# A change to a kernel

A Trainium2 kernel in raw Bass. Each change is traced through the code before it is run; then its result is given, and at the end why.

## The inputs

From the reference program:

~~~python
kernel_name = 'mk_recurrent_d2_jaxref_r8_1112e0'
~~~

The reference program's inputs, by name, type and shape:

~~~text
L0_attn_x: float32 [16, 256, 128]
L0_attn_W_qkv: float32 [384, 128]
L0_attn_W_out: float32 [128, 128]
L0_attn_b_out: float32 [128]
L0_ffn_gate_w: float32 [128, 8]
L0_ffn_w1: float32 [8, 128, 64]
L0_ffn_b1: float32 [8, 64]
L0_ffn_w2: float32 [8, 64, 128]
L0_ffn_b2: float32 [8, 128]
L1_attn_theta_K: float32 [128, 128]
L1_attn_theta_V: float32 [128, 128]
L1_attn_theta_Q: float32 [128, 128]
L1_attn_W0: float32 [128, 128]
L1_attn_b0: float32 [128]
L1_ffn_Wg: float32 [128, 8]
L1_ffn_W1: float32 [8, 128, 512]
L1_ffn_b1: float32 [8, 512]
L1_ffn_W2: float32 [8, 512, 128]
L1_ffn_b2: float32 [8, 128]
~~~

## The kernel

This version passes the check below. Parts that the changes do not touch are left out, as marked.

~~~python
from contextlib import ExitStack
import concourse.bass as bass
from concourse import mybir
F32 = mybir.dt.float32
BF16 = mybir.dt.bfloat16
I32 = mybir.dt.int32
U32 = mybir.dt.uint32
ALU = mybir.AluOpType
ACT = mybir.ActivationFunctionType
AX = mybir.AxisListType
P = 128
LN_EPS = 1e-5
# ... lines 13 to 26 left out
HALVES = 2
UNIT = HALVES * P
RING = 4
ROW = P + 2
COL_ID, COL_W = P, P + 1
CHOICES = 2
def two_block_kernel(nc, x, W_qkv, W_out, b_out, gate_w, w1_0, b1_0, w2_0, b2_0,
                     theta_K, theta_V, theta_Q, W0, b0, Wg, W1, b1, W2, b2, out):
    seqs, seq_len, D = x.shape
    E = gate_w.shape[1]
    HID0 = E * w1_0.shape[2]
    F = W1.shape[2]
    assert D == P and seq_len == 2 * P
    n_tiles = seqs * seq_len // P
    groups = n_tiles // TILES
    J0 = HID0 // P
# ... lines 43 to 56 stand in the diff
            return ctx.enter_context(nc.sbuf_tensor(name, shape, dt))
        def bank(name):
            return ctx.enter_context(nc.psum_tensor(name, [P, 512], F32))
        def sem(name):
            return ctx.enter_context(nc.semaphore(name))
        x_all = sb("x_all", [P, n_tiles, D])
        w1_all = sb("w1_all", [P, E, F])
        w2_all = sb("w2_all", [P, HT, D])
# ... lines 65 to 69 left out
        nat = sb("nat", [P, 8, P])
# ... lines 71 to 74 left out
        b2_all = sb("b2_all", [P, E, D])
# ... lines 76 to 85 left out
        b1T = sb("b1T", [P, HT + J0])
# ... lines 87 to 94 left out
        expert_of = sb("expert_of", [E, J0, P], BF16)
        before = sb("before", [P, P], BF16)
# ... lines 97 to 103 stand in the diff
        v4 = [sb(f"v4{b}", [P, TILES]) for b in range(2)]
        seed = [sb(f"seed{b}", [P, TILES], I32) for b in range(2)]
# ... lines 106 to 134 left out
        slot = [sb(f"slot_{i}", [P, CHOICES, TILES], U32) for i in range(2)]
        filled = sb("filled", [P, E])
        send = [[sb(f"send{i}_{c}", [P, TILES, ROW]) for c in range(CHOICES)] for i in range(2)]
        cnt_f = sb("cnt_f", [1, E])
# ... lines 139 to 145 stand in the diff
        nT = [sb(f"nT_{i}", [P, TILES, P]) for i in range(2)]
        qkT = [sb(f"qkT_{i}", [P, TILES, P]) for i in range(2)]
# ... lines 148 to 154 left out
        s1 = sb("s1", [P, n_tiles, D])
        ring = sb("ring", [P, RING, HALVES, ROW])
# ... lines 157 to 165 stand in the diff
        res_c = [w1_all[:, :, :].rearrange("p e (a d) -> p (e a) d", d=D), w2_all[:, :, :]]
        psA = [bank(f"psA{i}") for i in range(2)]
# ... lines 168 to 176 stand in the diff
        w_small = sem("w_small")
        w_l0 = sem("w_l0")
        w_l1 = sem("w_l1")
        consts = sem("consts")
        pool_order = sem("pool_order")
        prep_ps = sem("prep_ps")
        prep_sb = sem("prep_sb")
        prep_dve = sem("prep_dve")
        count_order = sem("count_order")
# ... lines 186 to 203 stand in the diff
            "kT_ps", "kT_ready", "qT_ps", "qT_ready", "n_ps", "n_ready", "qk_ps", "qk_ready",
            "cross_ps", "cross_ready", "res_ps", "res_ready",
            "qk_raw", "cross_raw", "res_raw", "s1_raw",
# ... lines 207 to 212 left out
            "u1_ps", "u1_ready", "res2_ps", "res2_ready", "u2_ps", "u2_ready", "o_ps",
            "s1_ready",
# ... lines 215 to 230 stand in the diff
        assert J0 == 4 and JOINS_C == 3 and LEVELS == 7
        PERIOD = (
            "C kT", "C landed", "C qT", "D half4", "A ln0", "B hid0 0", "C gram_q", "D join4",
            "A xt0", "C sel1", "C resid", "B hid0 1", "D half5", "C gram_n", "A lg0", "D join5",
            "B hid0 2", "A k", "C gram_x", "A sel0", "D turn", "B hid0 3", "C half1", "D half6",
# ... lines 236 to 242 stand in the diff
                    if stage in stages:
                        work(step, p - LAG[stage] if LAG[stage] else p, (par + LAG[stage]) % 2)
            period(0, 0, "A")
            period(1, 1, "AB")
            period(2, 0, "ABC")
            with eng.Fori(3, groups - 1, 2) as p:
                period(p, 1)
# ... lines 250 to 262 stand in the diff
            half = groups // 2
            sp.dma_start(x_all[:, 0:TILES, :], x_rows[:, 0:TILES, :]).then_inc(x_in[0], 16)
            for n, w in ((NAT_Q, W_qkv[0:D, :]), (NAT_K, W_qkv[D:2 * D, :]),
                         (NAT_V, W_qkv[2 * D:3 * D, :]), (NAT_OUT, W_out),
                         (NAT_TK, theta_K), (NAT_TV, theta_V), (NAT_TQ, theta_Q), (NAT_W0, W0)):
                sp.dma_start(nat[:, n, :], w).then_inc(w_small, 16)
            sp.dma_start(w1_l0[:, :, :], w1_0.rearrange("e d h -> d e h")).then_inc(w_l0, 16)
            sp.dma_start(w2_l0[:, :, :], w2_0.rearrange("e h d -> (e h) d")
                         .rearrange("(j p) d -> p j d", p=P)).then_inc(w_l0, 16)
            sp.dma_start(x_all[:, TILES:, :], x_rows[:, TILES:, :]).then_inc(x_in[1], 16)
# ... lines 273 to 302 stand in the diff
                    sp.dma_start(res_c[c][:, g * TILES:(g + 1) * TILES, :],
                                 results[at:at + GW, :].rearrange("(t p) d -> p t d", p=P)
                                 ).then_inc(res_in[g], 16)
            for g in range(groups):
                sp.wait_ge(S["x2_ready"], g + 1)
                sp.dma_start(out_rows[:, g * TILES:(g + 1) * TILES, :],
                             x_all[:, g * TILES:(g + 1) * TILES, :]).then_inc(S["x_out"], 16)
            sp.wait_ge(S["x_out"], 16 * groups)
        @block.gpsimd
        def _(pool):
            done = [0]
            def ordered(ins):
                ins.then_inc(pool_order, 1)
# ... lines 316 to 318 left out
            pool.affine_select(out=ident[:, :], in_=ident[:, :], compare_op=ALU.not_equal, fill=1.0,
                               base=0, pattern=[[-1, P]], channel_multiplier=1).then_inc(consts, 1)
            pool.memset(ones_row[:, :], 1.0)
            pool.memset(v0[:, :, D:D + 1], 1.0)
            for e in range(E):
                pool.memset(rank_w[:, :, e:e + 1], float(E - e))
            pool.memset(mask_x[:, 0::2, :], -RATE)
            pool.memset(mask_x[:, 1::2, :], 1.0)
            for e in range(E):
# ... lines 328 to 334 stand in the diff
            pool.memset(mask_q[:, :], 1.0)
            pool.memset(mask_lv[:, :, :], 0.0)
            ordered(pool.memset(expert_of[:, :, :], 0.0))
            pool.affine_select(out=mask_n[:, :], in_=mask_n[:, :], compare_op=ALU.is_gt, fill=0.0,
                               base=0, pattern=[[1, P]], channel_multiplier=-1)
            pool.affine_select(out=mask_q[:, :], in_=mask_q[:, :], compare_op=ALU.is_ge, fill=0.0,
# ... lines 341 to 349 stand in the diff
            for lv in range(LEVELS):
                b = 1 << lv
                odd = mask_lv[:, lv, :].rearrange("p (n a b) -> p n a b", a=2, b=b)[:, :, 1, :]
                ordered(pool.memset(odd, 1.0))
                ordered(pool.affine_select(out=odd, in_=odd, compare_op=ALU.is_ge, fill=0.0, base=0,
                                           pattern=[[-2 * b, P // (2 * b)], [0, b]],
                                           channel_multiplier=1))
                last = pool.affine_select(out=odd, in_=odd, compare_op=ALU.is_ge, fill=0.0,
                                          base=b - 1, pattern=[[2 * b, P // (2 * b)], [0, b]],
# ... lines 359 to 365 stand in the diff
                        wait_on(pool, n, g + 1)
                    pool.sem_inc(apart, 1)
                def four(m):
                    return m.unsqueeze(1).broadcast_to([P, TILES, P])
# ... lines 370 to 373 left out
                elif step == "landed" and not (isinstance(g, int) and g == 0):
                    pool.wait_ge(S["rows_sent"], g * GROUP_SENDS)
                    pool.sem_inc(S["rows_landed"], 1)
                elif step == "gram_q":
                    ready("qk_raw")
                    pool.tensor_tensor(qkT[par][:, :, :], raw[0][:, :, :], four(mask_q[:, :]),
                                       ALU.mult).then_inc(S["qk_ready"], 1)
                elif step == "gram_x":
                    ready("cross_raw")
                    pool.tensor_tensor(crossT[par][:, :, :], raw[1][:, :, :], mask_x[:, :, :],
                                       ALU.mult).then_inc(S["cross_ready"], 1)
                elif step == "resid":
                    ready("res_raw")
                    pool.tensor_tensor(res[par][:, :, :], res[par][:, :, :], four(cb0[:, :]),
                                       ALU.subtract).then_inc(S["res_ready"], 1)
                elif step == "rank":
                    ready("xn1_ready")
                    for c in range(CHOICES):
                        last = pool.tensor_copy(send[par][c][:, :, COL_ID:COL_ID + 1].bitcast(I32),
# ... lines 393 to 398 stand in the diff
                            pool.indirect_dma_start(
                                routed[:, :], bass.IndirectOffsetOnAxis(ap=slot[par][:, c, t:t + 1], axis=0),
                                send[par][c][:, t, :], None).then_inc(S["rows_sent"], 16)
                elif step == "att":
                    ready("s0_raw")
                    pool.tensor_tensor(s0[par][:, :, :], s0[par][:, :, :], four(bias_rows[:, 0, :]),
                                       ALU.add).then_inc(S["s0_ready"], 1)
                elif step == "out":
# ... lines 407 to 425 stand in the diff
                    pool.wait_ge(S["x2_ready"], g - 1)
                pool.wait_ge(S["s1_ready"], groups)
                pool.tensor_tensor(mix2[g % 2][:, :, :], s1[:, g * TILES:(g + 1) * TILES, :],
                                   res_c[0][:, g * TILES:(g + 1) * TILES, :],
                                   ALU.mult).then_inc(S["mix_ready"], 1)
# ... lines 431 to 442 left out
        def _(pe):
            mm = nc.tensor.matmul
            tr = nc.tensor.transpose
            pe.wait_ge(consts, 2)
# ... lines 447 to 454 left out
            mm(psB[0][:, 0:2 * D], ones_row[:, :], rows[:, :], start=True, stop=True).then_inc(prep_ps, 1)
# ... lines 456 to 459 left out
            mm(psB[1][:, 0:P], nat[:, NAT_V, :], woutT[:, :], start=True, stop=True)
            mm(psB[1][:, P:2 * P], nat[:, NAT_TK, :], w0T[:, :], start=True, stop=True)
# ... lines 462 to 467 stand in the diff
                def ready(name, per=1, k=1):
                    wait_on(pe, name, g * per + k)
                h, xT0, xT = g, xnT0[par], xnT1[par]
                if step == "xt0":
                    ready("xn0_ready")
                    wait_on(pe, "s0_raw", g)
# ... lines 474 to 493 left out
                elif step == "q":
                    ready("k0_ready")
                    mm(psA[0][:, :], wqT[:, :], xT0[:, :], start=True, stop=True).then_inc(S["q0_ps"], 1)
# ... lines 497 to 597 left out
                elif step.startswith("join"):
# ... lines 599 to 602 left out
                    if lv == JOINS_C + 1:
                        wait_on(pe, "s1_raw", g)
# ... lines 605 to 634 left out
                elif step == "out":
                    ready("u2_ready")
                    ready("qk_ready")
                    for t in range(TILES):
                        o = psD[1][:, col(t)]
                        mm(o, xT[:, col(t)], m_out[:, :], start=True, stop=False)
                        if t % 2:
# ... lines 642 to 672 stand in the diff
            f = nc.scalar.activation
# ... lines 674 to 680 left out
            f(b1T[:, :], psA[1][:, 3 * P:3 * P + HT + J0], ACT.Copy).then_inc(prep_sb, 1)
# ... lines 682 to 687 left out
            for n in range(2):
# ... lines 689 to 694 stand in the diff
                def ready(name, per=1, k=1):
                    wait_on(act, name, g * per + k)
                if step == "xt0":
                    ready("xt0_ps")
                    f(xnT0[par][:, :], psA[0][:, :], ACT.Copy).then_inc(S["xt0_ready"], 1)
                elif step == "v":
                    ready("v0_ps")
                    f(v0[:, :, 0:D], tiles(psA[1]), ACT.Copy).then_inc(S["v0_ready"], 1)
                elif step == "kv":
                    ready("kv0_ps")
                    f(kv0[:, :, :], psA[1][:, :].rearrange("p (s d) -> p s d", s=2)[:, :, 0:D + 1],
                      ACT.Copy).then_inc(S["kv0_ready"], 1)
# ... lines 707 to 711 left out
                elif step == "selT":
                    ready("selT_ps")
                    f(selT[par][:, :], psA[0][0:E, :], ACT.Copy)
                    f(selT_b[par][:, :], psA[0][0:E, :], ACT.Copy).then_inc(S["selTb_ready"], 1)
                elif step == "att":
# ... lines 717 to 720 left out
                    last.then_inc(S["s0_raw"], 1)
                elif step.startswith("hid0"):
                    j = int(step[4:])
                    ready("hid0_ps", J0, j + 1)
                    f(h0T[:, j, :], psB[0][:, :], ACT.Gelu,
                      bias=b1T[:, HT + j:HT + j + 1]).then_inc(S["gelu0_ready"], 1)
# ... lines 727 to 735 left out
                elif step == "xt1":
                    ready("xt1_ps")
                    f(xnT1[par][:, :], psB[1][:, :], ACT.Copy).then_inc(S["xt1_ready"], 1)
                elif step == "kT":
                    ready("kT_ps")
                    f(kT[:, :], psC[0][:, :], ACT.Copy).then_inc(S["kT_ready"], 1)
                elif step == "qT":
                    ready("qT_ps")
                    f(qT[:, :], psC[1][:, :], ACT.Copy).then_inc(S["qT_ready"], 1)
                elif step == "gram_q":
                    ready("one_ready")
                    ready("qk_ps")
                    f(raw[0][:, :, :], tiles(psC[1]), ACT.Copy, bias=1.0).then_inc(S["qk_raw"], 1)
                elif step == "gram_x":
                    ready("cross_ps")
                    f(raw[1][:, :, :], tiles(psC[0]), ACT.Copy, bias=1.0).then_inc(S["cross_raw"], 1)
                elif step == "resid":
                    ready("res_ps")
                    f(res[par][:, :, :], tiles(psC[1]), ACT.Copy).then_inc(S["res_raw"], 1)
                elif step.startswith("half"):
# ... lines 756 to 758 left out
                    f(pn[c][:, :, :], tiles((psC, psD)[c][0]), ACT.Copy).then_inc(S[f"p{lv}_ready"], 1)
# ... lines 760 to 767 left out
                    f(upd[:, 1::2, :], tiles(psD[0])[:, 0:2, :], ACT.Copy).then_inc(S["u2_ready"], 1)
                elif step == "out":
                    ready("o_ps")
# ... lines 771 to 790 stand in the diff
                    act.wait_ge(S["x2_ready"], g - 1)
                f(th1[g % 2][:, :, :], res_c[0][:, g * TILES:(g + 1) * TILES, :], ACT.Tanh,
                  scale=0.5).then_inc(S["silu1_ready"], 1)
        @block.vector
# ... lines 795 to 800 stand in the diff
                    dve.wait_ge(S[s], value)
                dve.sem_inc(apart, 1)
            dve.wait_ge(prep_dve, 1)
            v.tensor_tensor(m_res[:, :], tvT[:, :], psB[1][:, P:2 * P], ALU.subtract).then_inc(prep_dve, 1)
            dve.wait_ge(prep_dve, 2)
            v.tensor_scalar(m_res[:, :], m_res[:, :], RATE, None, ALU.mult).then_inc(prep_sb, 1)
# ... lines 807 to 814 stand in the diff
                return ap.unsqueeze(2).broadcast_to([P, TILES, E])
            def layer_norm(b, h, link, to):
# ... lines 817 to 833 left out
                if b == 1:
                    wait_on(dve, "rows_landed", h - 1)
# ... lines 836 to 839 left out
            def shifted(b, ps, link, h):
                G = gates[b]
# ... lines 842 to 844 left out
                v.tensor_tensor(d, lg, bc(G["m4"][:, :]), ALU.subtract).then_inc(S[f"lg{b}_read"], 1)
                wait_on(dve, f"lg{b}_read", h + 1)
                v.tensor_scalar(d, d, EXP_FLOOR, None, ALU.max).then_inc(S[f"d{b}_ready"], 1)
            def two_largest(b, link, h):
                G = gates[b]
                d, tie, first, d2 = (G[n][:, :, :] for n in ("d_lg", "tie", "first", "d2"))
# ... lines 851 to 861 left out
            def softmax(b, link, h):
                G = gates[b]
# ... lines 864 to 871 left out
            def work(step, g, par):
# ... lines 873 to 891 left out
                elif step == "tok0":
                    softmax(0, in_a, g)
                    G = gates[0]
# ... lines 895 to 918 left out
                elif step == "mix0":
# ... lines 920 to 927 left out
                    v.scalar_tensor_tensor(xg, mix[:, :, :], 0.5, xg, ALU.mult,
                                           ALU.add).then_inc(S["x1_ready"], 1)
# ... lines 930 to 939 left out
                elif step == "pw1":
                    softmax(1, in_c, g)
                    G = gates[1]
# ... lines 943 to 950 left out
                    v.tensor_tensor(pw[:, :, :], ex, bc(m4), ALU.mult).then_inc(S["pw_ready"], 1)
                    ready("pw_ready")
                    v.tensor_tensor(pick[:, 0], G["first"][:, :, :], pw[:, :, :], ALU.mult)
# ... lines 954 to 956 left out
                elif step == "rank":
                    G = gates[1]
# ... lines 959 to 964 left out
                    v.tensor_tensor(pick[:, 2], G["first"][:, :, :], place[:, :, :], ALU.mult)
                    in_c(v.tensor_tensor(pick[:, 3], G["tie"][:, :, :], place[:, :, :], ALU.mult))
                    for c in range(CHOICES):
                        last = v.tensor_reduce(slot_f[:, c, :], pick[:, 2 + c], AX.X, ALU.add)
# ... lines 969 to 974 stand in the diff
                                           ALU.add, ALU.mult).then_inc(S["n_ready"], 1)
                    wait_apart(g + 1, "one_ready", "n_ready")
                    v.copy_predicated(xinvT[par][:, :, :], four(mask_lv[:, 0, :].bitcast(I32)),
# ... lines 978 to 990 left out
                elif step == "cross":
                    ready("res2_ps")
                    v.tensor_tensor(res2[:, :, :], tiles(psD[1])[:, 0:2, :], res[par][:, 1::2, :],
# ... lines 994 to 1045 stand in the diff
                dve.wait_ge(S["mix_ready"], g + 1)
                dve.wait_ge(S["silu1_ready"], g + 1)
                v.scalar_tensor_tensor(m, th1[g % 2][:, :, :], 1.0, m, ALU.add,
                                       ALU.mult).then_inc(count_order, 1)
                dve.wait_ge(count_order, counted[0] + g + 1)
                v.scalar_tensor_tensor(x_all[:, ts, :], m, 0.5, x_all[:, ts, :], ALU.mult,
                                       ALU.add).then_inc(S["x2_ready"], 1)
            for g in range(groups):
                ts = slice(g * TILES, (g + 1) * TILES)
                dve.wait_ge(res_in[g], 16 * CHOICES)
                v.tensor_tensor(res_c[0][:, ts, :], res_c[0][:, ts, :], res_c[1][:, ts, :],
                                ALU.add).then_inc(S["sum_ready"], 1)
# ... lines 1058 to 1083 left out
~~~

## The check

Each version is built for the chip and then run in the instruction-level simulator with its race detector on. The run must end, and the outputs must be finite and agree with the reference within bounds. A version can fail by a data race, a semaphore race, a deadlock, NaN or inf, wrong values, a read of memory that it has not written, or a refusal by the build. The simulator fills memory that was never written with NaN and refuses most reads of bytes that still belong to an earlier tile.

## Change 1, to the kernel above

~~~diff
--- before.py
+++ after.py
@@ -43,14 +43,15 @@
     JF = F // P
     HT = E * JF
     tokens = n_tiles * P
-    REGION = tokens + UNIT
+    REGION = tokens + 2 * UNIT
+    FILLINGS = 3
     GROUP_SENDS = 16 * CHOICES * TILES
     GW = TILES * P
     RATE = 2.0 * LR / D
     x_rows = x.rearrange("s (h p) d -> p (s h) d", p=P)
     out_rows = out.rearrange("s (h p) d -> p (s h) d", p=P)
     routed = nc.dram_tensor("routed", (E * REGION, ROW), F32, kind="Internal").ap()
-    results = nc.dram_tensor("results", (CHOICES * tokens + UNIT, D), F32, kind="Internal").ap()
+    results = nc.dram_tensor("results", (CHOICES * tokens + 2 * FILLINGS * UNIT, D), F32, kind="Internal").ap()
     ctx = ExitStack()
     with ctx:
         def sb(name, shape, dt=F32):
@@ -97,7 +98,7 @@
         ones_b = sb("ones_b", [P, P], BF16)
         region0 = sb("region0", [P, E])
         ids = sb("ids", [P, CHOICES, n_tiles], I32)
-        fill = sb("fill", [P, HALVES, ROW])
+        fill = sb("fill", [P, 2, HALVES, ROW])
         rank_w = sb("rank_w", [P, TILES, E])
         stats = [sb(f"stats{b}", [P, TILES, 6]) for b in range(2)]
         mv = [sb(f"mv{b}", [P, TILES, 2]) for b in range(2)]
@@ -139,7 +140,7 @@
         cnt_i = sb("cnt_i", [1, E], I32)
         units_i = sb("units_i", [1, E], I32)
         bound_f = sb("bound_f", [1, E + 1])
-        table = sb("table", [1, 2 * E + 1], I32)
+        table = sb("table", [1, 2 * E + 2], I32)
         kT = sb("kT", [P, GW])
         qT = sb("qT", [P, GW])
         raw = [sb(f"raw{i}", [P, TILES, P]) for i in range(2)]
@@ -157,9 +158,9 @@
         xu = sb("xu", [P, HALVES, D])
         xuT = sb("xuT", [P, UNIT])
         h1T = h0T[:, 0:JF, 0:UNIT]
-        yb = sb("yb", [P, HALVES, D])
-        yw = sb("yw", [P, HALVES, D])
-        y_to = sb("y_to", [P, HALVES], U32)
+        yw = nat[:, 0:2 * HALVES, :].rearrange("p (i a) d -> p i a d", i=2)
+        yb = nat[:, 2 * HALVES:3 * HALVES, :]
+        y_to = sb("y_to", [P, 2, HALVES], U32)
         y_wt = sb("y_wt", [P, HALVES])
         th1 = [hg0T[:, i, :].rearrange("p (t d) -> p t d", t=TILES) for i in range(2)]
         mix2 = [hg0T[:, 2 + i, :].rearrange("p (t d) -> p t d", t=TILES) for i in range(2)]
@@ -168,9 +169,9 @@
         psB = [bank(f"psB{i}") for i in range(2)]
         psC = [bank(f"psC{i}") for i in range(2)]
         psD = [bank(f"psD{i}") for i in range(2)]
-        psH = [*psA, *psB]
-        psX = psC[0]
-        psY = psC[1]
+        psH = psA
+        psX = psB[0]
+        psY = [psB[1], psC[0]]
         def tiles(ps):
             return ps[:, :].rearrange("p (t d) -> p t d", t=TILES)
         x_in = [sem(f"x_in{i}") for i in range(2)]
@@ -186,18 +187,21 @@
         apart = sem("apart")
         table_ready = sem("table_ready")
         fill_in = sem("fill_in")
+        prefilled = sem("prefilled")
+        ring_given = sem("ring_given")
+        all_landed = sem("all_landed")
         res_in = [sem(f"res_in{g}") for g in range(groups)]
         order = {st: sem(f"order_{st}") for st in "ABC"}
         S = {n: sem(n) for n in (
             "stats0_ready", "stats1_ready", "xn0_ready", "xt0_ps", "xt0_ready", "k0_ps", "k0_ready", "v0_ps", "v0_ready", "q0_ps",
             "q0_ready", "lg0_ps", "lg0_read", "d0_ready", "tanh0_ready", "sel0_ready", "sel_ready", "kv0_ps",
-            "kv0_ready", "att_ps", "z0_ready", "s0_raw", "s0_ready", "selT_ps", "selT_ready", "selTb_ready",
+            "kv0_ready", "att_ps", "z0_ready", "s0_raw", "s0_ready", "selT_ps", "selTb_ready",
             "hid0_ps",
             "gelu0_ready",
             "selb_ps",
             "hg0_ready",
             "y0_ps", "gg0_ready", "silu0_ready", "x1_ready", "xn1_ready", "xt1_ps", "xt1_ready",
-            "lg1_ps", "lg1_read", "sel1_ready", "d1_ready", "tanh1_ready", "pw_ready", "rank_ps", "rank_read",
+            "lg1_ps", "lg1_read", "sel1_ready", "d1_ready", "tanh1_ready", "pw_ready", "rank_ps",
             "slots_ready", "copy_sent",
             "rows_sent",
             "rows_landed",
@@ -215,16 +219,19 @@
             "unit_in",
             "ring_free",
             "xu_ready", "xuT_ps", "xuT_ready",
-            "hid_ps", "gelu_ready",
-            "y_ps",
+            "hid_ps",
+            "gelu_ready",
+            "h1_free",
             "yb_ready",
             "yw_ready",
-            "y_sent",
+            "y_sent0", "y_sent1",
             "y_landed",
             "sum_ready", "mix_ready", "silu1_ready", "x2_ready", "x_out",
         )}
         SEEDED = {"s0_raw": 1, "s1_raw": 1, "lg1_read": 1, f"xinvT{JOINS_C}_ready": 1,
-                  "rows_landed": 2}
+                  "rows_landed": 2,
+                  "yb_ready": 1, "y_landed": 2, "unit_in": 1, "ring_free": RING, "h1_free": JF,
+                  "gelu_ready": JF, "yw_ready": 1}
         def wait_on(eng, name, value):
             eng.wait_ge(S[name], value + SEEDED.get(name, 0))
         LAG = {"A": 0, "B": 1, "C": 2, "D": 3}
@@ -236,7 +243,17 @@
             "C pw1", "A q", "C join1", "D join6", "A tok0", "B y0", "C rank", "B mix0", "C half2",
             "D u1", "A v", "D cross", "C join2", "A kv", "D u2", "A selT", "D out", "B ln1",
             "C half3", "A att", "C join3", "B xt1", "B lg1")
-        def first_pass(eng, work):
+        CLOSE = (
+            "C kT", "C landed", "C sel1", "C qT", "D half4", "C gram_n", "C pw1", "D join4", "C gram_q",
+            "C rank", "D half5", "C resid", "C gram_x", "D join5", "C half1", "D turn", "C join1",
+            "D half6", "C half2", "D join6", "C join2", "D u1", "C half3", "D cross", "C join3",
+            "D u2", "D out", "E half4",
+            "U first", "U hid 0", "E join4", "U gelu 0", "U hid 1", "E half5", "U out 0", "E join5",
+            "U hid 2", "E turn", "U out 1", "E half6", "U hid 3", "E join6", "U out 2", "E u1",
+            "U hid 4", "E cross", "U out 3", "E u2", "U hid 5", "E out", "U out 4", "U hid 6",
+            "U out 5", "U hid 7", "U out 6")
+        assert E == 8
+        def first_pass(eng, work, unit_work):
             def period(p, par, stages="ABCD"):
                 for entry in PERIOD:
                     stage, step = entry.split(" ", 1)
@@ -250,13 +267,29 @@
                 period(p + 1, 0)
             period(groups - 1, 1)
             period(groups, 0, "BCD")
-            period(groups + 1, 1, "CD")
-            period(groups + 2, 0, "D")
-        MAX_UNITS = (CHOICES * tokens) // UNIT + E
+            for entry in CLOSE:
+                stage, step = entry.split(" ", 1)
+                if stage == "U":
+                    what, *k = step.split()
+                    unit_work(what, *map(int, k))
+                else:
+                    g = groups - 2 if stage == "D" else groups - 1
+                    work(step, g, g % 2)
+        MAX_UNITS = (CHOICES * tokens) // UNIT + 2 * E
         def unit_bounds(eng):
             eng.wait_ge(table_ready, 1)
-            return [eng.value_load(table[0:1, e:e + 1], min_val=0, max_val=MAX_UNITS)
+            return [eng.value_load(table[0:1, e:e + 1], min_val=E, max_val=MAX_UNITS)
                     for e in range(E + 1)]
+        def other_units(eng, hid, out):
+            bounds = unit_bounds(eng)
+            for e in range(E):
+                hid(bounds[e], e)
+                out(bounds[e] - 1, e - 1 if e else E - 1, e)
+                with eng.Fori(bounds[e] + 1, bounds[e + 1]) as u:
+                    hid(u, e)
+                    out(u - 1, e, e)
+            out(bounds[E] - 1, E - 1, None)
+            return bounds
         block = ctx.enter_context(nc.Block())
         @block.sync
         def _(sp):
@@ -273,30 +306,41 @@
             sp.dma_start(w1_all[:, :, :], W1.rearrange("e d f -> d e f")).then_inc(w_l1, 16)
             sp.dma_start(w2_all[:, :, :], W2.rearrange("e f d -> (e f) d")
                          .rearrange("(k p) d -> p k d", p=P)).then_inc(w_l1, 16)
-            sp.sem_inc(S["unit_in"], 1)
+            sp.wait_ge(consts, 2)
+            for e in range(E):
+                sp.dma_start(routed[e * REGION:e * REGION + 2 * UNIT, :]
+                             .rearrange("(n p) d -> p n d", p=P),
+                             ring[:, 2 * (e % 2):2 * (e % 2) + 2, :, :]
+                             .rearrange("p r a d -> p (r a) d")).then_inc(prefilled, 16)
+            sp.wait_ge(prefilled, 16 * E)
+            sp.sem_inc(ring_given, 1)
+            sp.sem_inc(S["unit_in"], SEEDED["unit_in"])
             bounds = unit_bounds(sp)
+            free = [sp.value_load(table[0:1, E + 1 + e:E + 2 + e], min_val=e * REGION,
+                                  max_val=e * REGION + tokens) for e in range(E)]
             wait_on(sp, "rows_landed", groups)
             for e in range(E):
-                free = sp.value_load(table[0:1, E + 1 + e:E + 2 + e], min_val=e * REGION,
-                                     max_val=e * REGION + tokens)
-                sp.dma_start(routed[bass.ds(free, UNIT), :].rearrange("(a p) d -> p a d", p=P),
-                             fill[:, :, :]).then_inc(fill_in, 16)
+                sp.dma_start(routed[bass.ds(free[e], UNIT), :].rearrange("(a p) d -> p a d", p=P),
+                             fill[:, e % 2, :, :]).then_inc(fill_in, 16)
             sp.wait_ge(fill_in, 16 * E)
             def load_unit(u, row):
-                sp.wait_ge(S["unit_in"], u * 16 + 1)
+                wait_on(sp, "unit_in", u * 16)
                 sp.sem_inc(apart, 1)
-                sp.wait_ge(S["ring_free"], u + 1)
+                wait_on(sp, "ring_free", u - RING + 1)
                 sp.dma_start(ring[:, bass.ds(u % RING, 1), :, :].rearrange("p r a d -> p (r a) d"),
                              routed[bass.ds(row, UNIT), :].rearrange("(a p) d -> p a d", p=P)
                              ).then_inc(S["unit_in"], 16)
             for e in range(E):
+                load_unit(e, e * REGION)
+            for e in range(E):
                 with sp.Fori(bounds[e], bounds[e + 1]) as u:
-                    load_unit(u, nc.s_assert_within((u - bounds[e]) * UNIT + e * REGION,
-                                                    e * REGION, e * REGION + tokens))
+                    load_unit(u, nc.s_assert_within((u - bounds[e] + 1) * UNIT + e * REGION,
+                                                    e * REGION, e * REGION + tokens + UNIT))
             load_unit(bounds[E], 0)
-            sp.wait_ge(S["unit_in"], bounds[E] * 16 + 17)
-            sp.wait_ge(S["y_landed"], bounds[E] + 1)
+            load_unit(bounds[E] + 1, 0)
+            wait_on(sp, "unit_in", (bounds[E] + 2) * 16)
             sp.sem_inc(apart, 1)
+            sp.wait_ge(all_landed, 1)
             for g in range(groups):
                 for c in range(CHOICES):
                     at = c * tokens + g * GW
@@ -328,7 +372,8 @@
                 pool.memset(region0[:, e:e + 1], float(e * REGION))
             pool.memset(ones_b[:, :], 1.0)
             pool.memset(before[:, :], 1.0)
-            pool.memset(fill[:, :, :], 0.0)
+            pool.memset(fill[:, :, :, :], 0.0)
+            pool.memset(ring[:, :, :, :], 0.0)
             for c in range(CHOICES):
                 pool.iota(ids[:, c, :], pattern=[[P, n_tiles]], base=c * tokens, channel_multiplier=1)
             pool.memset(mask_n[:, :], -RATE)
@@ -341,9 +386,14 @@
                                base=0, pattern=[[1, P]], channel_multiplier=-1)
             pool.affine_select(out=before[:, :], in_=before[:, :], compare_op=ALU.is_gt, fill=0.0,
                                base=0, pattern=[[1, P]], channel_multiplier=-1)
-            for a in range(HALVES):
-                pool.iota(fill[:, a, COL_ID:COL_ID + 1].bitcast(I32), pattern=[[0, 1]],
-                          base=CHOICES * tokens + a * P, channel_multiplier=1)
+            ringed = ring[:, :, :, :]
+            for parity in range(2):
+                for n in range(FILLINGS):
+                    for a in range(HALVES):
+                        at = (fill[:, parity, a, COL_ID:COL_ID + 1] if n == 0 else
+                              ringed[:, 2 * parity + n - 1, a, COL_ID:COL_ID + 1])
+                        pool.iota(at.bitcast(I32), pattern=[[0, 1]], channel_multiplier=1,
+                                  base=CHOICES * tokens + ((parity * FILLINGS + n) * HALVES + a) * P)
             eo = expert_of[:, :, :].rearrange("e j (a h) -> e (j a) h", h=HID0 // E)
             pool.affine_select(out=eo, in_=eo, compare_op=ALU.not_equal, fill=1.0,
                                base=0, pattern=[[-1, E], [0, HID0 // E]], channel_multiplier=1)
@@ -359,7 +409,7 @@
                                           channel_multiplier=-1)
             last.then_inc(consts, 1)
             pool.sem_inc(S["rows_landed"], SEEDED["rows_landed"])
-            pool.sem_inc(S["y_landed"], 1)
+            pool.sem_inc(S["y_landed"], SEEDED["y_landed"])
             def work(step, g, par):
                 def ready(*names):
                     for n in names:
@@ -393,6 +443,8 @@
                                                 ids[:, c, group].unsqueeze(2))
                     pool.tensor_copy(send[par][1][:, :, 0:D],
                                      send[par][0][:, :, 0:D]).then_inc(S["copy_sent"], 1)
+                    if isinstance(g, int) and g == 0:
+                        pool.wait_ge(ring_given, 1)
                     ready("copy_sent", "slots_ready")
                     for t in range(TILES):
                         for c in range(CHOICES):
@@ -407,19 +459,32 @@
                     ready("s1_raw")
                     pool.tensor_tensor(s1[:, group, :], s1[:, group, :],
                                        four(bias_rows[:, 1, :]), ALU.add).then_inc(S["s1_ready"], 1)
-            first_pass(pool, work)
-            pool.wait_ge(S["rows_sent"], groups * GROUP_SENDS)
-            pool.sem_inc(S["rows_landed"], 1)
-            bounds = unit_bounds(pool)
-            with pool.Fori(0, bounds[E]) as u:
-                pool.wait_ge(S["yw_ready"], u + 1)
+            def send_results(u, par):
+                wait_on(pool, "yw_ready", u + 1)
                 pool.sem_inc(apart, 1)
                 for a in range(HALVES):
                     pool.indirect_dma_start(
-                        results[:, :], bass.IndirectOffsetOnAxis(ap=y_to[:, a:a + 1], axis=0),
-                        yw[:, a, :], None).then_inc(S["y_sent"], 16)
-                pool.wait_ge(S["y_sent"], (u + 1) * (16 * HALVES))
-                pool.sem_inc(S["y_landed"], 1)
+                        results[:, :], bass.IndirectOffsetOnAxis(ap=y_to[:, par, a:a + 1], axis=0),
+                        yw[:, par, a, :], None).then_inc(S[f"y_sent{par}"], 16)
+                if not (isinstance(u, int) and u == 0):
+                    pool.wait_ge(S[f"y_sent{1 - par}"], (u + par) * (8 * HALVES))
+                    pool.sem_inc(S["y_landed"], 1)
+            def unit_work(what, k=0):
+                if what == "first":
+                    pool.wait_ge(S["rows_sent"], groups * GROUP_SENDS)
+                    pool.sem_inc(S["rows_landed"], 1)
+                elif what == "out":
+                    send_results(k, k % 2)
+            first_pass(pool, work, unit_work)
+            send_results(E - 1, 1)
+            pool.wait_ge(table_ready, 1)
+            pairs_end = pool.value_load(table[0:1, 2 * E + 1:2 * E + 2], min_val=E,
+                                        max_val=MAX_UNITS + 1)
+            with pool.Fori(E, pairs_end, 2) as u:
+                send_results(u, 0)
+                send_results(u + 1, 1)
+            pool.wait_ge(S["y_sent1"], pairs_end * (8 * HALVES))
+            pool.sem_inc(all_landed, 1)
             for g in range(groups):
                 pool.wait_ge(S["sum_ready"], g + 1)
                 if g >= 2:
@@ -462,6 +527,7 @@
             mm(psB[1][:, 2 * P:3 * P], nat[:, NAT_TQ, :], w0T[:, :], start=True, stop=True).then_inc(prep_ps, 1)
             pe.wait_ge(prep_sb, 5)
             pe.wait_ge(w_l0, 32)
+            pe.sem_inc(S["h1_free"], SEEDED["h1_free"])
             def col(t):
                 return slice(t * P, (t + 1) * P)
             def work(step, g, par):
@@ -642,31 +708,39 @@
                             mm(o, crossT[par][:, t, :], upd[:, t - 1, :], start=False, stop=False)
                         last = mm(o, qkT[par][:, t, :], upd[:, t, :], start=False, stop=True)
                     last.then_inc(S["o_ps"], 1)
-            first_pass(pe, work)
-            pe.wait_ge(w_l1, 32)
-            bounds = unit_bounds(pe)
-            wait_on(pe, "s1_raw", groups)
             def turn(u):
                 pe.wait_ge(S["xu_ready"], u + 1)
                 for a in range(HALVES):
                     last = tr(psX[:, a * P:(a + 1) * P], xu[:, a, :], ident[:, :])
                 last.then_inc(S["xuT_ps"], 1)
-            turn(0)
-            for e in range(E):
-                with pe.Fori(bounds[e], bounds[e + 1]) as u:
-                    pe.wait_ge(S["xuT_ready"], u + 1)
-                    for j in range(JF):
-                        mm(psH[j][:, 0:UNIT], w1_all[:, e, j * P:(j + 1) * P], xuT[:, :],
-                           start=True, stop=True).then_inc(S["hid_ps"], 1)
-                    turn(u + 1)
-                    pe.wait_ge(S["yb_ready"], u + 1)
+            def hid(u, e):
+                pe.wait_ge(S["xuT_ready"], u + 1)
+                for j in range(JF):
+                    if j % 2 == 0:
+                        wait_on(pe, "gelu_ready", (u - 1) * JF + j + 2)
+                    last = mm(psH[j // 2][:, (j % 2) * UNIT:(j % 2 + 1) * UNIT],
+                              w1_all[:, e, j * P:(j + 1) * P], xuT[:, :], start=True, stop=True)
+                    if j % 2:
+                        last.then_inc(S["hid_ps"], 1)
+                turn(u + 1)
+            def out(u, f, e):
+                wait_on(pe, "yb_ready", u)
+                for k in range(JF):
+                    wait_on(pe, "gelu_ready", u * JF + k + 1)
                     for a in range(HALVES):
-                        for k in range(JF):
-                            if a == 0:
-                                pe.wait_ge(S["gelu_ready"], u * JF + k + 1)
-                            last = mm(psY[:, a * P:(a + 1) * P], h1T[:, k, a * P:(a + 1) * P],
-                                      w2_all[:, e * JF + k, :], start=(k == 0), stop=(k == JF - 1))
-                    last.then_inc(S["y_ps"], 1)
+                        last = mm(psY[a][:, 0:D], h1T[:, k, a * P:(a + 1) * P],
+                                  w2_all[:, f * JF + k, :], start=(k == 0), stop=(k == JF - 1))
+                    last.then_inc(S["h1_free"], 1)
+            def unit_work(what, k=0):
+                if what == "first":
+                    pe.wait_ge(w_l1, 32)
+                    turn(0)
+                elif what == "hid":
+                    hid(k, k)
+                elif what == "out":
+                    out(k, k, None)
+            first_pass(pe, work, unit_work)
+            other_units(pe, hid, out)
         @block.scalar
         def _(act):
             load_small(act)
@@ -689,6 +763,7 @@
                 f(b2_all[:, n * E // 2:(n + 1) * E // 2, :], tiles(psC[n]), ACT.Copy)
             f(wvo[:, :], psB[1][:, 0:P], ACT.Copy)
             f(m_out[:, :], psB[1][:, 2 * P:3 * P], ACT.Copy).then_inc(prep_dve, 1)
+            act.sem_inc(S["gelu_ready"], SEEDED["gelu_ready"])
             act.sem_inc(S["s0_raw"], SEEDED["s0_raw"])
             act.sem_inc(S["s1_raw"], SEEDED["s1_raw"])
             def work(step, g, par):
@@ -771,20 +846,31 @@
                     act.sem_inc(apart, 1)
                     f(s1[:, bass.ds(g * TILES, TILES), :], tiles(psD[1]),
                       ACT.Copy).then_inc(S["s1_raw"], 1)
-            first_pass(act, work)
-            bounds = unit_bounds(act)
             def turned(u):
                 act.wait_ge(S["xuT_ps"], u + 1)
                 f(xuT[:, :], psX[:, 0:UNIT], ACT.Copy).then_inc(S["xuT_ready"], 1)
-            turned(0)
-            for e in range(E):
-                with act.Fori(bounds[e], bounds[e + 1]) as u:
-                    for j in range(JF):
-                        n = e * JF + j
-                        act.wait_ge(S["hid_ps"], u * JF + j + 1)
-                        f(h1T[:, j, :], psH[j][:, 0:UNIT], ACT.Gelu,
-                          bias=b1T[:, n:n + 1]).then_inc(S["gelu_ready"], 1)
-                    turned(u + 1)
+            def gelus(u, e):
+                for j in range(JF):
+                    n = e * JF + j
+                    if j % 2 == 0:
+                        act.wait_ge(S["hid_ps"], u * (JF // 2) + j // 2 + 1)
+                    wait_on(act, "h1_free", (u - 1) * JF + j + 1)
+                    f(h1T[:, j, :], psH[j // 2][:, (j % 2) * UNIT:(j % 2 + 1) * UNIT], ACT.Gelu,
+                      bias=b1T[:, n:n + 1]).then_inc(S["gelu_ready"], 1)
+            def out(u, f, e):
+                if e is not None:
+                    gelus(u + 1, e)
+            def unit_work(what, k=0):
+                if what == "first":
+                    turned(0)
+                elif what == "hid":
+                    turned(k + 1)
+                elif what == "gelu":
+                    gelus(0, 0)
+                elif what == "out":
+                    gelus(k + 1, k + 1)
+            first_pass(act, work, unit_work)
+            other_units(act, lambda u, e: turned(u + 1), out)
             for g in range(groups):
                 act.wait_ge(S["sum_ready"], g + 1)
                 if g >= 2:
@@ -795,6 +881,11 @@
         def _(dve):
             v = nc.vector
             links = dict.fromkeys("ABC", 0)
+            counted = [0]
+            def then(ins):
+                ins.then_inc(count_order, 1)
+                counted[0] += 1
+                dve.wait_ge(count_order, counted[0])
             CHAIN = {"A": CHAIN_A, "B": CHAIN_B, "C": CHAIN_C}
             def wait_apart(value, *signals):
                 for s in signals:
@@ -807,8 +898,9 @@
             dve.wait_ge(consts, 2)
             dve.sem_inc(S["lg1_read"], SEEDED["lg1_read"])
             dve.sem_inc(S[f"xinvT{JOINS_C}_ready"], SEEDED[f"xinvT{JOINS_C}_ready"])
-            dve.sem_inc(S["yb_ready"], 1)
-            dve.sem_inc(S["ring_free"], RING)
+            dve.sem_inc(S["yb_ready"], SEEDED["yb_ready"])
+            dve.sem_inc(S["ring_free"], SEEDED["ring_free"])
+            dve.sem_inc(S["yw_ready"], SEEDED["yw_ready"])
             v.tensor_copy(filled[:, :], region0[:, :]).then_inc(prep_dve, 1)
             dve.wait_ge(prep_dve, 3)
             def bc(ap):
@@ -969,6 +1061,8 @@
                     in_c(last)
                     v.tensor_copy(slot[par][:, :, :], slot_f[:, :, :]).then_inc(S["slots_ready"], 1)
                     assert links["C"] == CHAIN_C, links
+                    if isinstance(g, int) and g == groups - 1:
+                        make_table()
                 elif step == "gram_n":
                     ready("n_ps")
                     v.scalar_tensor_tensor(nT[par][:, :, :], tiles(psC[0]), 1.0, four(mask_n[:, :]),
@@ -994,52 +1088,63 @@
                                     ALU.add).then_inc(S["res2_ready"], 1)
             dve.wait_ge(x_in[0], 16)
             dve.wait_ge(x_in[1], 16)
-            first_pass(dve, work)
-            counted = [0]
-            def then(ins):
-                ins.then_inc(count_order, 1)
-                counted[0] += 1
-                dve.wait_ge(count_order, counted[0])
-            then(v.tensor_tensor(cnt_f[:, :], filled[0:1, :], region0[0:1, :], ALU.subtract))
-            then(v.tensor_scalar(cnt_i[:, :], cnt_f[:, :], float(UNIT - 1), None, ALU.add))
-            then(v.tensor_scalar(units_i[:, :], cnt_i[:, :], UNIT.bit_length() - 1, None,
-                                 ALU.logical_shift_right))
-            then(v.tensor_scalar(cnt_f[:, :], units_i[:, :], 1.0, None, ALU.max))
-            then(v.memset(bound_f[:, 0:1], 0.0))
-            for e in range(E):
-                then(v.tensor_tensor(bound_f[:, e + 1:e + 2], bound_f[:, e:e + 1],
-                                     cnt_f[:, e:e + 1], ALU.add))
-            v.tensor_copy(table[:, E + 1:2 * E + 1], filled[0:1, :])
-            v.tensor_copy(table[:, 0:E + 1], bound_f[:, :]).then_inc(table_ready, 1)
-            bounds = unit_bounds(dve)
+            def make_table():
+                then(v.tensor_tensor(cnt_f[:, :], filled[0:1, :], region0[0:1, :], ALU.subtract))
+                then(v.tensor_scalar(cnt_i[:, :], cnt_f[:, :], float(UNIT - 1), None, ALU.add))
+                then(v.tensor_scalar(units_i[:, :], cnt_i[:, :], UNIT.bit_length() - 1, None,
+                                     ALU.logical_shift_right))
+                then(v.tensor_scalar(cnt_f[:, :], units_i[:, :], 2.0, -1.0, ALU.max, ALU.add))
+                then(v.memset(bound_f[:, 0:1], float(E)))
+                for e in range(E):
+                    then(v.tensor_tensor(bound_f[:, e + 1:e + 2], bound_f[:, e:e + 1],
+                                         cnt_f[:, e:e + 1], ALU.add))
+                then(v.tensor_scalar(units_i[:, 0:1], bound_f[:, E:E + 1], 1.0, None, ALU.add))
+                v.tensor_scalar(table[:, 2 * E + 1:2 * E + 2], units_i[:, 0:1], 1, 1,
+                                ALU.logical_shift_right, ALU.logical_shift_left)
+                v.tensor_copy(table[:, E + 1:2 * E + 1], filled[0:1, :])
+                v.tensor_copy(table[:, 0:E + 1], bound_f[:, :]).then_inc(table_ready, 1)
             def take(u):
-                dve.wait_ge(S["unit_in"], u * 16 + 17)
+                wait_on(dve, "unit_in", u * 16 + 16)
                 v.tensor_scalar(xu[:, :, :],
                                 ring[:, bass.ds(u % RING, 1), :, 0:D].rearrange("p r a d -> p (r a) d"),
                                 1.0, None, ALU.mult).then_inc(S["xu_ready"], 1)
-            take(0)
-            for e in range(E):
-                with dve.Fori(bounds[e], bounds[e + 1]) as u:
-                    dve.wait_ge(S["xuT_ps"], u + 1)
-                    take(u + 1)
-                    dve.wait_ge(S["y_ps"], u + 1)
-                    v.tensor_tensor(yb[:, :, :], psY[:, 0:UNIT].rearrange("p (a d) -> p a d", a=HALVES),
-                                    b2_all[:, e, :].unsqueeze(1).broadcast_to([P, HALVES, D]),
-                                    ALU.add).then_inc(S["yb_ready"], 1)
-                    dve.wait_ge(S["y_landed"], u + 1)
-                    at = ring[:, bass.ds(u % RING, 1), :, :]
-                    v.tensor_scalar(y_to[:, :].unsqueeze(2),
-                                    at[:, :, :, COL_ID:COL_ID + 1].bitcast(I32)
-                                    .rearrange("p r a d -> p (r a) d"), 0.0, None, ALU.add)
-                    v.tensor_scalar(y_wt[:, :].unsqueeze(2), at[:, :, :, COL_W:COL_W + 1]
-                                    .rearrange("p r a d -> p (r a) d"), 1.0, None,
-                                    ALU.mult).then_inc(S["ring_free"], 1)
-                    dve.wait_ge(S["ring_free"], u + 1 + RING)
-                    dve.wait_ge(S["yb_ready"], u + 2)
-                    for a in range(HALVES):
-                        last = v.tensor_scalar(yw[:, a, :], yb[:, a, :], y_wt[:, a:a + 1], None,
-                                               ALU.mult)
-                    last.then_inc(S["yw_ready"], 1)
+            def take_ahead(u):
+                dve.wait_ge(S["xuT_ps"], u + 2)
+                take(u + 2)
+            def results_of(u, f):
+                wait_on(dve, "h1_free", (u + 1) * JF)
+                wait_on(dve, "yw_ready", u)
+                for a in range(HALVES):
+                    last = v.tensor_tensor(yb[:, a, :], psY[a][:, 0:D], b2_all[:, f, :], ALU.add)
+                last.then_inc(S["yb_ready"], 1)
+                wait_on(dve, "y_landed", u - 1)
+                at = ring[:, bass.ds(u % RING, 1), :, :]
+                mine = bass.ds(u % 2, 1)
+                v.tensor_scalar(y_to[:, mine, :].rearrange("p r a -> p (r a)").unsqueeze(2),
+                                at[:, :, :, COL_ID:COL_ID + 1].bitcast(I32)
+                                .rearrange("p r a d -> p (r a) d"), 0.0, None, ALU.add)
+                v.tensor_scalar(y_wt[:, :].unsqueeze(2), at[:, :, :, COL_W:COL_W + 1]
+                                .rearrange("p r a d -> p (r a) d"), 1.0, None,
+                                ALU.mult).then_inc(S["ring_free"], 1)
+                wait_on(dve, "ring_free", u + 1)
+                wait_on(dve, "yb_ready", u + 1)
+                for a in range(HALVES):
+                    last = v.tensor_scalar(yw[:, mine, a, :], yb[:, a:a + 1, :], y_wt[:, a:a + 1],
+                                           None, ALU.mult)
+                last.then_inc(S["yw_ready"], 1)
+            def unit_work(what, k=0):
+                if what == "first":
+                    take(0)
+                    dve.wait_ge(S["xuT_ps"], 1)
+                    take(1)
+                elif what == "hid":
+                    take_ahead(k)
+                elif what == "out":
+                    results_of(k, k)
+            first_pass(dve, work, unit_work)
+            bounds = other_units(dve, lambda u, e: take_ahead(u), lambda u, f, e: results_of(u, f))
+            wait_on(dve, "yw_ready", bounds[E])
+            dve.sem_inc(S["yw_ready"], 1)
             def finish(g):
                 ts = slice(g * TILES, (g + 1) * TILES)
                 m = mix2[g % 2][:, :, :]
~~~

### Trace

1. Hunks in order.
   - REGION grows to tokens + 512; `results` gains 2·3·256 = 1536 spare rows.
   - `fill` gets a parity axis; `table` goes to 2E+2.
   - `yw` (two slots) and `yb` become views of `nat`; `y_to` is doubled.
   - psH = psA, psX = psB[0], psY = [psB[1], psC[0]].
   - New semaphores are prefilled, ring_given, all_landed, h1_free and y_sent0/1. y_ps, selT_ready and rank_read go. Six seeds are named.
   - CLOSE replaces the last two drain periods and weaves in units 0..7; `other_units` runs the rest.
   - SP prefills `routed` from `ring` and loads two units past the end.
   - Pool fills `ring`, then sends results two deep.
   - PE, ACT and DVE get new unit bodies; the table is made inside "C rank".

2. Space. `fill` adds 1040 bytes per partition. `yb` and `yw` give back 2048. `y_to` and `table` add about 12. SBUF shrinks. Semaphores rise by about two.

3. Does anything still need `nat` when `yw`/`yb` overwrite it? Its printed readers are the prep matmuls. The first yb write needs h1_free 2·JF, raised by PE long after prep in program order, and matmuls complete in order. `yw` occupies blocks 0..3 and `yb` 4..5 of 8, so they are disjoint.

4. Prefill. `ring[:, 2*(e%2):2*(e%2)+2]` gives [128,4,130], matching `(n p) d` over 512 rows. The Pool memset of `ring` stands before the iotas with an `ordered` memset between, and `last.then_inc(consts, 1)` follows. SP waits `consts` 2. SP waits prefilled 16·E, then raises ring_given; Pool takes `ring_given` before the first group's sends. Row writes into `routed` are therefore ordered, and SP reuses `ring` only afterwards.

5. Can a unit read unwritten rows? With count c < 256, the fill covers c..c+255 and the prefill covers up to 511, so both mandatory units are whole. With c ≥ 256 the fill completes the last unit. The top fill row is tokens+255, inside REGION. Loads after `fill_in` see everything landed.

6. Dummy destinations. The ids reach base + 11·128 + 127, below the 1536 spare rows. Two units may be in flight: could they share a row? Units 0..7 alternate expert parity. Unit 7 to 8 goes from expert 7 to expert 0. `max(units,2)-1` gives every expert at least one later unit, so adjacent experts alternate there as well. Within one expert's later units only the last holds dummies. Within a unit the n = 0 and n = 2 fillings have distinct ids. No overlap arises.

7. Table. bound[0] = 8, and each expert adds max(units,2)-1. The `then` waits separate each dependent operation. `pairs_end` is (bE+1) rounded down to even. table_ready sits on the last copy. `counted` is now defined before `first_pass`, so `make_table` finds it, and `finish` uses the same count. The update of `filled` is in left-out lines; it precedes the linked `in_c(last)`.

8. Sending. u=1 waits y_sent0 ≥ 2·16 = 32, which is both halves of unit 0. u=2 waits y_sent1 ≥ 32; u=3 waits y_sent0 ≥ 64. Each value is the full total issued on that semaphore, so no partial mix can meet it, as the Trainium skill's DMA page requires. y_landed is then 2+u, and DVE at u waits u+1, which means units up to u-2 have landed: exactly the slot being overwritten.
   - If bE is odd, unit bE is a resend from slot 1. Pool wants yw_ready bE+2; the DVE's last `sem_inc` supplies it. That slot still holds unit bE-2, landed already, so the same rows get the same values.
   - Finally y_sent1 ≥ pairs_end·16 holds, and y_sent0 was awaited by the last odd send. all_landed precedes the reads of `results`.

9. PE and ACT. hid(0): `(u-1)*JF+j+2` plus seed 4 gives 2 and 4, both met by the seed. hid(1) at j=0 wants 6, meaning both gelus of psA[0] are done. hid_ps counts two per unit, and ACT wants u·2 + j//2 + 1. Two finished groups share a bank, so the second `start` harms no open sum. gelus(1) at j waits h1_free 4+j+1, raised by out(0) at k=j. PE out(0) waits gelu_ready 4+k+1. In CLOSE, hid 1 precedes out 0 on every engine, so gelus(1) finds its banks filled.

10. Is there a cycle through the ring? take(3) comes at hid 1, before results_of(0); four slots hold units 0..3. take(4) at hid 2 needs ring_free 5, given by results_of(0) at out 0, which is earlier. The last hid takes unit bE+1; SP loads it at row 0. turn(u+1) waits xu_ready u+2, and DVE stays one ahead. xuT is rewritten only after the transpose that follows hid's matmuls.

11. results_of waits h1_free (u+1)·4+4, so both psY banks are complete. PE out(u) waits yb_ready u+1, so the previous read is done. yw_ready u+1 guards yb and y_wt. Slices `yw[:, mine, a, :]` and `yb[:, a:a+1, :]` are both [P,1,D].

12. Do unit banks collide with stage E? Its printed half and out steps use psD, while units use psA, psB and psC[0]. Stage C finishes psC before "E half4". turn(0) waits xu_ready, raised by DVE after its C steps; the gelus follow ACT's C reads. The dropped `s1_raw` wait protected no bank that units write.

13. Reordered C steps: gram_n now precedes gram_q, and rank comes earlier. Every C and D step of PERIOD appears once in CLOSE. The PE waits of gram_n and the bank of rank are in left-out lines, so this order cannot be closed fully. DVE still waits n_ps and one_ready itself.

14. No fault follows from the printed lines. The riskiest new access is the reuse of `yw`'s slots and the odd resend, closed by `pool.wait_ge(S[f"y_sent{1 - par}"], ...)` with y_landed. The reordered gram steps remain the residual risk, as a possible data race. The version is expected to pass.

Verdict before the run: it passes the check (chance of passing: 77 in 100).

### Result

The version passed the check.

## Why change 1 passed

A near version failed with a data race:

~~~text
PsumBankConflict: PSUM bank conflict (core 0): PE WRITE(psD0) and the earlier Activation READ(psD0) both use PSUM bank 6, partitions 0-31, and nothing orders them: the earlier instruction is Activation instruction #302 and engine PE is only synchronized with Activation instructions through #301.
Prior Instruction I-4179 : ACT Activation wait:S[u2_ps]>=7 out=[dt.float32@upd_set+128:[[512, 128], [256, 2], [1, 128]]] in=[dt.float32@psD0_set:[[512, 128], [1, 256]], 0, 1, 0] func=ActivationFunctionType.Copy  update:S[u2_ready]++1
[cut]
~~~

From that version to this one (the hunks that bear on the fault; 8 others are left out):

~~~diff
--- before.py
+++ after.py
@@ -247,5 +248,5 @@
             "C rank", "D half5", "C resid", "C gram_x", "D join5", "C half1", "D turn", "C join1",
             "D half6", "C half2", "D join6", "C join2", "D u1", "C half3", "D cross", "C join3",
-            "D u2", "E half4", "D out",
+            "D u2", "D out", "E half4",
             "U first", "U hid 0", "E join4", "U gelu 0", "U hid 1", "E half5", "U out 0", "E join5",
             "U hid 2", "E turn", "U out 1", "E half6", "U hid 3", "E join6", "U out 2", "E u1",
~~~

The easiest place to break was bank 6, `psD[0]`, where group groups-1 of the D recurrence (now stage E) starts while group groups-2 ends. ACT's "u2" reads it: `f(upd[:, 1::2, :], tiles(psD[0])[:, 0:2, :], ACT.Copy).then_inc(S["u2_ready"], 1)`. The printed ACT "half" step reads `(psC, psD)[c][0]`, so PE's half4 fills the same bank; PE's half lines are left out.

PE's "out" step opens with `ready("u2_ready")`. This version's CLOSE has "D u2", "D out", "E half4", so PE has waited for that read before it writes the bank again. PERIOD gives the same protection: "D out" ends one period before the next "D half4".

The near version had "D u2", "E half4", "D out". Its message names an Activation read of psD0 with `wait:S[u2_ps]>=7` and `update:S[u2_ready]++1`, and a PE write to psD0 synchronized only through #301, while the read is #302. The PE instruction is cut from the message; it is likely E half4's matmul.

The message gives the rule: two engines on one PSUM bank and quadrant need an order. The Trainium skill's PSUM page says the same of trn2. The simulator's pass shows nothing of the chip.

The trace in hindsight. The forecast was right. Steps 8 to 11 decided most of it: their counts for sends, gelus, ring and yb hold when recounted. The place where the near version failed was not reached: step 12 compared the unit banks with stage E's psD, but never D's u2 read with E's half4 write in psD[0].

False in step 1: "Six seeds are named"; the diff adds seven, yb_ready, y_landed, unit_in, ring_free, h1_free, gelu_ready and yw_ready. Also "gains 2·3·256 = 1536 spare rows"; 256 were there already, so the gain is 1280.

Step 13 rested on left-out PE lines for gram_n and rank; the pass settles its doubt about the reordered C steps in the simulator.

To carry over. When a drain schedule interleaves the last two groups of one recurrence, check for each reused PSUM bank that the writing engine has already passed a wait on the earlier group's last read of it. Here that wait sat in a later step, `ready("u2_ready")` in "out", so moving one step ahead of it lost the order.
